# A change to a kernel

A Trainium2 kernel in Tile for eight cores. Each change is traced through the code before it is run; then its result is given, and at the end why.

## The inputs

From the reference program:

~~~python
kernel_name = 'mk_decoder_postln_d1_seqx_r4_565eb8'
~~~

The reference program's inputs, by name, type and shape, before any split over the cores:

~~~text
x: bfloat16 [8, 512, 256]
ctx_1024: bfloat16 [8, 512, 256]
L0_attn_Wq: bfloat16 [256, 256]
L0_attn_bq: bfloat16 [256]
L0_attn_Wk: bfloat16 [256, 64]
L0_attn_bk: bfloat16 [64]
L0_attn_Wv: bfloat16 [256, 64]
L0_attn_bv: bfloat16 [64]
L0_attn_Wo: bfloat16 [256, 256]
L0_attn_bo: bfloat16 [256]
L0_xattn_W_Q: bfloat16 [16, 256, 64]
L0_xattn_W_K: bfloat16 [16, 256, 64]
L0_xattn_W_V: bfloat16 [16, 256, 64]
L0_xattn_W_O: bfloat16 [16, 64, 256]
L0_xattn_b_Q: bfloat16 [16, 64]
L0_xattn_b_K: bfloat16 [16, 64]
L0_xattn_b_V: bfloat16 [16, 64]
L0_xattn_b_O: bfloat16 [256]
L0_ffn_gate_w: bfloat16 [256, 64]
L0_ffn_shared_gate_w: bfloat16 [256, 1]
L0_ffn_shared_gate_up_w: bfloat16 [256, 1024]
L0_ffn_shared_down_w: bfloat16 [512, 256]
L0_ffn_expert_gate_up_w: bfloat16 [64, 256, 256]
L0_ffn_expert_down_w: bfloat16 [64, 128, 256]
~~~

## The kernel

This version passes the check below. Parts that the changes do not touch are left out, as marked.

~~~python
import numpy as np
import concourse.bass as bass
from concourse import mybir
from concourse.libnrt import PhysicalAddress
from concourse.replica_groups import get_dma_mask_from_physical, logical_to_physical_core_id
BF = mybir.dt.bfloat16
F32 = mybir.dt.float32
I32 = mybir.dt.int32
AF = mybir.ActivationFunctionType
ALU = mybir.AluOpType
AX = mybir.AxisListType.X
GROUPS = [list(range(8))]
MAGIC = 12582912.0
_ALL = ("core_a", "core_b", "hbm")
DUMP = None
def input_shard_spec():
    return {
        "x": (_ALL, None, None),
        "ctx_1024": (_ALL, None, None),
        "L0_ffn_expert_gate_up_w": (_ALL, None, None),
        "L0_ffn_expert_down_w": (_ALL, None, None),
    }
def to_first(logical, rank):
    me = logical_to_physical_core_id(logical, 0)
    there = logical_to_physical_core_id(logical - logical % 8 + rank, 0)
    return there, get_dma_mask_from_physical(me, there)
def _constants():
    p = np.arange(128)
    ident = np.eye(128, dtype=np.float32)
    negge = -(p[:, None] >= p[None, :]).astype(np.float32)
    ones = np.ones((128, 128), np.float32)
    neg4k = -4096 * ident
    reset = np.ones((128, 8, 32), np.float32)
    reset[:, :, 0] = 0
    iolo = np.broadcast_to(np.arange(16)[:, None], (16, 8)).reshape(1, 128)
    iohi = np.broadcast_to(np.arange(8)[:, None], (8, 8)).reshape(1, 64)
    dmask = (p[:, None] % 8 == np.arange(8)[None, :]).astype(np.float32)
    lomask = (p[:, None] // 8 == np.arange(16)[None, :]).astype(np.float32)
    e128 = np.broadcast_to((2048 - 128 * np.arange(8))[:, None], (8, 32)).reshape(1, 256)
    own = 128 * np.arange(8)[None, :] + p[:, None] + 128
    pcol = p[:, None].astype(np.float32)
    parts = dict(ident=ident, neg4k=neg4k, negge=negge, ones=ones, dmask=dmask, lomask=lomask,
                 iolo=np.broadcast_to(iolo, (128, 128)), iohi=np.broadcast_to(iohi, (128, 64)))
    parts32 = dict(reset=reset.reshape(128, 256), e128=np.broadcast_to(e128, (128, 256)), own=own, pcol=pcol,
                   ident=ident)
    return parts, parts32
def kernel(tc, ins, outs):
# ... lines 48 to 50 left out
    V, S, G, T, SY = nc.vector, nc.scalar, nc.gpsimd, nc.tensor, nc.sync
    out = outs[0]
    I = lambda n: ins[n]
    with ExitStack() as es:
        cp = es.enter_context(tc.tile_pool(name="const", bufs=1))
        wk = es.enter_context(tc.tile_pool(name="work", bufs=2))
        att = ExitStack()
        apool = att.enter_context(tc.tile_pool(name="attn", bufs=1))
        cur = {"p": apool}
        keep = {"wS", "sgl", "x2r", "x2b", "x2T", "gw", "sgu", "sdn", "egu", "edn", "zeros", "nhalf", "k16", "k32", "io", "eps"}
        pp = att.enter_context(tc.tile_pool(name="probs", bufs=6))
        ps = es.enter_context(tc.tile_pool(name="ps_s", bufs=2, space=bass.MemoryType.PSUM))
        pa = es.enter_context(tc.tile_pool(name="ps_a", bufs=2, space=bass.MemoryType.PSUM))
        pm = es.enter_context(tc.tile_pool(name="ps_m", bufs=2, space=bass.MemoryType.PSUM))
        dr = es.enter_context(tc.tile_pool(name="dram", bufs=1, space=bass.MemoryType.DRAM))
        def ct(name, shape, dt=BF):
            return (cp if name in keep else cur["p"]).tile(shape, dt, name=name)
        def load(name, shape, src, dt=BF, eng=None):
            t = ct(name, shape, dt)
            (eng or SY).dma_start(out=t[:], in_=src)
            return t
        def dump(name, ap):
            if DUMP is not None:
                DUMP(nc, name, ap)
# ... lines 75 to 82 left out
        k16 = ct("k16", [128, n16])
        k32 = ct("k32", [128, n32], F32)
# ... lines 85 to 94 left out
        K16, o = {}, 0
# ... lines 96 to 98 left out
        K32, o = {}, 0
# ... lines 100 to 105 left out
        G.dma_start(out=br[0:4, :].rearrange("g (h c) -> g h c", c=32)[:, :, 0:16],
                    in_=I("L0_attn_bq")[:].rearrange("(h g d) -> g h d", h=4, g=4))
        G.dma_start(out=br[4:5, :].rearrange("g (h c) -> g h c", c=32)[:, :, 0:16],
                    in_=I("L0_attn_bk")[:].rearrange("(g h d) -> g h d", g=1, h=4))
# ... lines 110 to 118 left out
        KT = ct("KT", [128, 16, 512])
# ... lines 120 to 123 left out
        WK = ct("WK", [128, 2, 16, 64])
# ... lines 125 to 127 left out
        WV = ct("WV", [128, 2, 16, 64])
# ... lines 129 to 131 left out
        WQ = ct("WQ", [128, 2, 16, 64])
# ... lines 133 to 136 left out
        WO = load("WO", [128, 8, 256], I("L0_xattn_W_O")[:, :, :].rearrange("(a b) e d -> (b e) a d", b=2))
        bO = load("bO", [128, 256], I("L0_xattn_b_O")[:].partition_broadcast(128), eng=G)
        gw = ct("gw", [128, 2, 65])
# ... lines 140 to 142 left out
        sgu = load("sgu", [128, 2, 1024], I("L0_ffn_shared_gate_up_w")[:, :].rearrange("(a p) n -> p a n", p=128))
        sdn = load("sdn", [128, 4, 256], I("L0_ffn_shared_down_w")[:, :].rearrange("(a p) n -> p a n", p=128))
        SY.dma_start(out=k32[:], in_=d32[:, :])
        SY.dma_start(out=k16[:, 128:], in_=d16[:, 128:])
        egu = load("egu", [128, 8, 2, 256], I("L0_ffn_expert_gate_up_w")[:, :, :].rearrange("e (a p) n -> p e a n", p=128))
        edn = load("edn", [128, 8, 256], I("L0_ffn_expert_down_w")[:, :, :].rearrange("e p n -> p e n"))
        ydram = dr.tile([4096, 256], BF, name="ydram")
        xtab = dr.tile([4096, 256], BF, name="xtab")
        zeros = ct("zeros", [128, 2048])
# ... lines 152 to 154 left out
        eps = ct("eps", [128, 1], F32)
        V.memset(eps[:], 1e-5)
        nhalf = ct("nhalf", [128, 4], F32)
        V.memset(nhalf[:], -0.5)
        def ln_stats(src, name):
            st = wk.tile([128, 6], F32, name=name + "_st")
            V.bn_stats(out=st[:], in_=src)
            mv = wk.tile([128, 2], F32, name=name + "_mv")
            V.bn_aggr(out=mv[:], in_=st[:])
            ve = wk.tile([128, 1], F32, name=name + "_ve")
            V.tensor_scalar(out=ve[:], in0=mv[:, 1:2], scalar1=1e-5, scalar2=None, op0=ALU.add)
            rs = wk.tile([128, 1], F32, name=name + "_rs")
            G.tensor_tensor(out=rs[:], in0=ve[:], in1=nhalf[:, 0:1], op=ALU.pow)
            return mv, rs
        def ln_apply(dst, src, mv, rs):
            V.tensor_scalar(out=dst, in0=src, scalar1=mv[:, 0:1], scalar2=rs[:], op0=ALU.subtract, op1=ALU.mult)
        def layernorm(src, dsts, name):
            mv, rs = ln_stats(src, name)
            for d in dsts:
                ln_apply(d, src, mv, rs)
# ... lines 175 to 184 left out
        VA = ct("VA", [128, 4, 16, 65])
        V.memset(VA[:, :, :, 64:65], 1.0)
        QT = ct("QT", [128, 8, 512])
        Z2 = ct("Z2", [128, 4, 16, 64])
        x2r = ct("x2r", [128, 4, 256], F32)
        x2b = ct("x2b", [128, 4, 256])
        x2T = ct("x2T", [128, 2, 512])
        rl = ct("rl", [128, 2, 4, 16, 1], F32)
        def transpose_in(src, dst, a, pool, act=False):
            t = pool.tile([128, 512], BF, name="m")
            for i in range(4):
                T.transpose(t[:, i * 128:(i + 1) * 128], src[:, i, a * 128:(a + 1) * 128], ident)
            if act:
                S.activation(out=dst[:, a, :], in_=t[:], func=AF.Copy)
            else:
                V.tensor_copy(out=dst[:, a, :], in_=t[:])
        def bias2():
            t = pm.tile([128, 32], BF, name="m")
            T.transpose(t[:], br2[:], ident[0:32, 0:32])
            V.tensor_copy(out=bcol2[:], in_=t[:])
        def q1proj(g, hf, pool, act=False):
            t = pool.tile([128, 256], F32, name="m")
            for a in range(2):
                T.matmul(t[:], wqp[:, a, g, :, :], xT[:, a, hf * 256:(hf + 1) * 256], start=a == 0, stop=a == 1)
            o = qT[:, g, hf * 256:(hf + 1) * 256]
            if act:
                S.activation(out=o, in_=t[:], func=AF.Identity, bias=bcols[:, g:g + 1])
            else:
                V.tensor_scalar(out=o, in0=t[:], scalar1=bcols[:, g:g + 1], scalar2=None, op0=ALU.add)
        def v1proj():
            t = pm.tile([128, 4, 64], F32, name="m")
            for kb in range(4):
                for a in range(2):
                    T.matmul(t[:, kb, :], xT[:, a, kb * 128:(kb + 1) * 128], wv[:, a, :], start=a == 0, stop=a == 1)
            V.tensor_tensor(out=va[:, :, :, 0:16], in0=t[:].rearrange("p k (h d) -> p k h d", h=4),
                            in1=bv[:].rearrange("p (o h d) -> p o h d", o=1, h=4).to_broadcast([128, 4, 4, 16]), op=ALU.add)
        open_ = {}
        def kproj(hp, a, pool):
            if a == 0:
                open_["k", hp] = pool.tile([128, 512], F32, name="m")
            t = open_["k", hp]
            T.matmul(t[:], WK[:, a, 2 * hp:2 * hp + 2, :], cT[:, a, :], start=a == 0, stop=a == 1)
            if a == 1:
                kt = wk.tile([128, 512], BF, name="kt")
                V.tensor_scalar(out=kt[:], in0=t[:], scalar1=bcol2[:, 8 + hp:9 + hp], scalar2=None, op0=ALU.add)
                for h2 in range(2):
                    r = slice(64 * h2, 64 * h2 + 64)
                    G.tensor_copy(out=KT[r, 2 * hp + h2, :], in_=kt[r, :])
        def vproj(kb, hf, a, pool):
            if a == 0:
                open_["v", kb, hf] = pool.tile([128, 512], F32, name="m")
            t = open_["v", kb, hf]
            T.matmul(t[:], cT[:, a, kb * 128:(kb + 1) * 128], WV[:, a, 8 * hf:8 * hf + 8, :], start=a == 0, stop=a == 1)
            if a == 1:
                V.tensor_tensor(out=VA[:, kb, 8 * hf:8 * hf + 8, 0:64], in0=t[:].rearrange("p (h e) -> p h e", e=64),
                                in1=bV[:, hf * 512:(hf + 1) * 512].rearrange("p (h e) -> p h e", e=64), op=ALU.add)
        def qproj(q0, n, part, half, pool):
            m = 512 // n
            if half == 0:
                open_["q", q0, part] = pool.tile([128, m, n], F32, name="m")
            t = open_["q", q0, part]
            for j in range(half * m // 2, (half + 1) * m // 2):
                hp = part * m + j
                for a in range(2):
                    T.matmul(t[:, j, :], WQ[:, a, 2 * hp:2 * hp + 2, :], x1T[:, a, q0:q0 + n], start=a == 0, stop=a == 1)
            if half == 1:
                V.tensor_tensor(out=QT[:, part * m:part * m + m, q0:q0 + n], in0=t[:],
                                in1=bcol2[:, part * m:part * m + m].rearrange("p (j o) -> p j o", o=1).to_broadcast([128, m, n]), op=ALU.add)
        acc1 = {}
        class Step1:
            lag = 0
            def __init__(self, tiles, g, h0):
                self.tiles, self.g, self.h0 = tiles, g, h0
                self.nq, self.nh = 128 * len(tiles), 2 // len(tiles)
            def scores(self):
                q0 = self.tiles[0] * 128
                st = ps.tile([128, self.nh, 4, self.nq], F32, name="s")
                for h in range(self.nh):
                    for kb in range(4):
                        T.matmul(st[:, h, kb, :], kTp[:, self.h0 + h, kb * 128:(kb + 1) * 128], qT[:, self.g, q0:q0 + self.nq], start=True, stop=True)
                self.p = pp.tile([128, self.nh, 4, self.nq], BF, name="p")
                S.activation(out=self.p[:], in_=st[:], func=AF.Exp, scale=0.25, bias=shift[:])
            def values(self):
                if self.g == 0 and self.h0 == 0:
                    for i in self.tiles:
                        acc1[i] = pa.tile([128, 272], F32, name="acc")
                for h in range(self.nh):
                    c = (self.g * 4 + self.h0 + h) * 17
                    for n_, i in enumerate(self.tiles):
                        for kb in range(4):
                            T.matmul(acc1[i][:, c:c + 17], self.p[:, h, kb, n_ * 128:(n_ + 1) * 128], va[:, kb, self.h0 + h, :],
                                     start=kb == 0, stop=kb == 3)
        class Step2:
            lag = 1
            def __init__(self, tiles, hp):
                self.tiles, self.hp = tiles, hp
                self.base = tiles[0] * 128
                self.pieces, o = [], 0
                for kb in range(tiles[-1] + 1):
                    q0 = max(0, kb * 128 - self.base)
                    self.pieces.append((kb, q0, 128 * len(tiles) - q0, o))
                    o += 128 * len(tiles) - q0
                self.o = o
            def scores(self):
                st = ps.tile([128, 2, 512], F32, name="s")
                self.p = p = pp.tile([128, 2, 512], BF, name="p")
# ... lines 291 to 301 left out
            def values(self):
                nt = len(self.tiles)
                per = 2 // nt
                if self.hp % per == 0:
                    acc1["c"] = pa.tile([128, nt, 2 * per, 65], F32, name="acc")
# ... lines 307 to 321 left out
        def sl(i):
            return slice(i * 128, (i + 1) * 128) if isinstance(i, int) else bass.ds(i * 128, 128)
        def kk(i):
            return i if isinstance(i, int) else "loop"
        def row(t, i):
            return t[:, i, :] if isinstance(i, int) else t[:, bass.ds(i, 1), :].rearrange("p o h -> p (o h)")
        def post1a(i):
            a3 = acc1[i][:].rearrange("p (h c) -> p h c", c=17)
            V.reciprocal(out=rl[:, 0, i], in_=a3[:, :, 16:17])
            z = wk.tile([128, 16, 16], BF, name="z1")
            V.tensor_tensor(out=z[:], in0=a3[:, :, 0:16], in1=rl[:, 0, i].to_broadcast([128, 16, 16]), op=ALU.mult)
            post1t(z, i)
        def post1t(z, i):
            zf = z[:].rearrange("p h d -> p (h d)")
            t = pm.tile([128, 2, 128], BF, name="m")
            for a in range(2):
                T.transpose(t[:, a, :], zf[:, a * 128:(a + 1) * 128], ident)
            tmp["zT", kk(i)] = wk.tile([128, 2, 128], BF, name="zT1")
            V.tensor_copy(out=tmp["zT", kk(i)][:], in_=t[:])
        def post1b(i):
            o_ = pm.tile([128, 256], F32, name="m")
            for a in range(2):
                T.matmul(o_[:], tmp["zT", kk(i)][:, a, :], wo[:, a, :], start=a == 0, stop=a == 1)
            pre = wk.tile([128, 256], F32, name="pre")
            V.tensor_tensor(out=pre[:], in0=o_[:], in1=row(xb, i), op=ALU.add)
            tmp["x", kk(i)] = wk.tile([128, 256], BF, name="x1b")
            layernorm(pre[:], [tmp["x", kk(i)][:], row(x1r, i)], "ln1")
            G.tensor_tensor(out=row(x1r, i), in0=row(x1r, i), in1=bO[:], op=ALU.add)
        def post1c(i):
            t = pm.tile([128, 2, 128], BF, name="m")
            for a in range(2):
                T.transpose(t[:, a, :], tmp["x", kk(i)][:, a * 128:(a + 1) * 128], ident)
            V.tensor_copy(out=x1T[:, :, sl(i)], in_=t[:])
        def post2a(i):
            post2t(Z2[:, i, :, :].rearrange("p h e -> p (h e)"), i)
        def post2t(zf, i):
            t = pm.tile([128, 8, 128], BF, name="m")
            for a in range(8):
                T.transpose(t[:, a, :], zf[:, a * 128:(a + 1) * 128], ident)
            tmp["zT", kk(i)] = wk.tile([128, 8, 128], BF, name="zT2")
            V.tensor_copy(out=tmp["zT", kk(i)][:], in_=t[:])
        def post2b(i):
            o_ = pm.tile([128, 256], F32, name="m")
            for a in range(8):
                T.matmul(o_[:], tmp["zT", kk(i)][:, a, :], WO[:, a, :], start=a == 0, stop=a == 7)
            pre = wk.tile([128, 256], F32, name="pre")
            V.tensor_tensor(out=pre[:], in0=o_[:], in1=row(x1r, i), op=ALU.add)
            tmp["pre", kk(i)] = pre[:], *ln_stats(pre[:], "ln1")
        def post2n(i):
            ln_apply(row(x2b, i), *tmp["pre", kk(i)])
        def post2r(i):
            ln_apply(row(x2r, i), *tmp["pre", kk(i)])
        z3T = ct("z3T", [128, 8, 128])
        def post2c(i, act=False):
            t = pm.tile([128, 2, 128], BF, name="m")
            for a in range(2):
                T.transpose(t[:, a, :], row(x2b, i)[:, a * 128:(a + 1) * 128], ident)
            if act:
                S.activation(out=x2T[:, :, sl(i)], in_=t[:], func=AF.Copy)
            else:
                V.tensor_copy(out=x2T[:, :, sl(i)], in_=t[:])
        wS = ct("wS", [128, 8, 4, 8])
        sgl = ct("sgl", [128, 4, 1], F32)
        def gate_l(i):
            lg = tmp["lg", kk(i)] = pm.tile([128, 65], F32, name="m")
            for a in range(2):
                T.matmul(lg[:], x2T[:, a, sl(i)], gw[:, a, :], start=a == 0, stop=a == 1)
        def gate_x(i):
            lg = tmp["lg", kk(i)]
            m8 = wk.tile([128, 8], F32, name="m8")
            V.max(out=m8[:], in_=lg[:, 0:64])
            nm = wk.tile([128, 1], F32, name="nm")
            V.tensor_scalar(out=nm[:], in0=m8[:, 0:1], scalar1=-1.0, scalar2=None, op0=ALU.mult)
            ex = wk.tile([128, 64], F32, name="ex")
            S.activation(out=ex[:], in_=lg[:, 0:64], func=AF.Exp, bias=nm[:])
            mk = wk.tile([128, 64], F32, name="mk")
            V.tensor_scalar(out=mk[:], in0=lg[:, 0:64], scalar1=m8[:, 7:8], scalar2=1.0, op0=ALU.is_ge, op1=ALU.subtract)
            S.activation(out=row(sgl, i), in_=lg[:, 64:65], func=AF.Copy)
            tmp["g", kk(i)] = ex, mk
        def gate_n(i):
            ex, mk = tmp["g", kk(i)]
            sm = wk.tile([128, 1], F32, name="sm")
            V.scalar_tensor_tensor(out=ex[:], in0=mk[:], scalar=1.0, in1=ex[:], op0=ALU.add, op1=ALU.mult, accum_out=sm[:])
            V.reciprocal(out=sm[:], in_=sm[:])
            w = wS[:, :, i, :] if isinstance(i, int) else wS[:, :, bass.ds(i, 1), :].rearrange("p s o e -> p (s o) e")
            V.scalar_tensor_tensor(out=w, in0=ex[:].rearrange("p (s e) -> p s e", s=8), scalar=sm[:],
                                   in1=mk[:].rearrange("p (s e) -> p s e", s=8), op0=ALU.mult, op1=ALU.add)
        def gate_a(i):
            gate_l(i)
            gate_x(i)
            gate_n(i)
        flag = ct("flag", [1, 1], I32)
        ok = ct("ok", [128, 128])
        def in_range(c0, c1):
            r = rl[:].rearrange("p a i h o -> p (a i h o)")[:, c0:c1]
            V.tensor_scalar(out=ok[:, c0:c1], in0=r, scalar1=1e-30, scalar2=None, op0=ALU.is_ge)
            V.scalar_tensor_tensor(out=ok[:, c0:c1], in0=r, scalar=1e25, in1=ok[:, c0:c1], op0=ALU.is_le, op1=ALU.mult)
        def count():
            cnt = wk.tile([128, 1], BF, name="cnt")
            with nc.allow_low_precision("whole numbers up to 128"):
                V.tensor_reduce(out=cnt[:], in_=ok[:], axis=AX, op=ALU.add)
            return cnt
        def check(cnt):
            t = pm.tile([1, 1], F32, name="m")
            T.matmul(t[:], cnt[:], K16["ones"][:, 0:1], start=True, stop=True)
            V.tensor_scalar(out=flag[:], in0=t[:], scalar1=16383.5, scalar2=None, op0=ALU.is_lt)
        def head_max(src, scale):
            mx = apool.tile([128, 1], F32, name="mx")
            V.tensor_reduce(out=mx[:], in_=src, axis=AX, op=ALU.max)
            V.tensor_scalar(out=mx[:], in0=mx[:], scalar1=-scale, scalar2=None, op0=ALU.mult)
            p = apool.tile([128, 512], BF, name="pf")
            S.activation(out=p[:], in_=src, func=AF.Exp, scale=scale, bias=mx[:])
            t = pm.tile([128, 4, 128], BF, name="m")
            for kb in range(4):
                T.transpose(t[:, kb, :], p[:, kb * 128:(kb + 1) * 128], ident)
            pT = apool.tile([128, 4, 128], BF, name="pT")
            V.tensor_copy(out=pT[:], in_=t[:])
            return pT
        def with_row_max(o3):
            zz = apool.tile([128, 16, 16], BF, name="zz")
            with tc.For_i(0, 4) as i:
                with tc.For_i(0, 16) as hd:
                    acc = pm.tile([128, 17], F32, name="m")
                    st = pa.tile([128, 512], F32, name="acc")
# ... lines 446 to 449 left out
                    r = apool.tile([128, 1], F32, name="rf")
# ... lines 451 to 455 left out
            with tc.For_i(0, 8) as hp:
                t = pm.tile([128, 512], F32, name="m")
# ... lines 458 to 460 left out
            ki = apool.tile([128, 512], I32, name="ki")
            G.iota(ki[:], pattern=[[1, 512]], base=0, channel_multiplier=0)
            kf = apool.tile([128, 512], F32, name="kf")
            V.tensor_copy(out=kf[:], in_=ki[:])
            qi = apool.tile([128, 4], I32, name="qi")
            G.iota(qi[:], pattern=[[128, 4]], base=0, channel_multiplier=1)
            qf = apool.tile([128, 4], F32, name="qf")
            V.tensor_copy(out=qf[:], in_=qi[:])
            z2 = apool.tile([128, 16, 64], BF, name="z2")
            with tc.For_i(0, 4) as i:
                hide = apool.tile([128, 512], F32, name="hide")
                V.tensor_scalar(out=hide[:], in0=kf[:], scalar1=qf[:, bass.ds(i, 1)], scalar2=-3e38, op0=ALU.is_gt, op1=ALU.mult)
                with tc.For_i(0, 16) as hd:
                    acc = pm.tile([128, 65], F32, name="m")
                    st = pa.tile([128, 512], F32, name="acc")
                    T.matmul(st[:], QT[:].rearrange("p a q -> p (a q)")[:, bass.ds((hd & 14) * 256 + i * 128, 128)], row(KT, hd), start=True, stop=True)
                    sm_ = apool.tile([128, 512], F32, name="scf")
# ... lines 478 to 481 left out
                    r = apool.tile([128, 1], F32, name="rf2")
# ... lines 483 to 487 left out
                pre = wk.tile([128, 256], F32, name="pre")
# ... lines 489 to 493 left out
        def at(n, f, *a):
            fill.setdefault(n, []).append((f, a))
# ... lines 496 to 503 left out
        def halves(n, f, *a):
            at(n, f, *a, 0, pm)
            at(n + 1, f, *a, 1, pm)
# ... lines 507 to 545 left out
        if True:
# ... lines 547 to 549 left out
            t = pa.tile([128, 32], BF, name="acc")
# ... lines 551 to 554 left out
            tk = pa.tile([128, 512], F32, name="acc")
            for a in range(2):
                T.matmul(tk[:], wkp[:, a, :, :], xT[:, a, :], start=a == 0, stop=a == 1)
            def kpad(h):
                r = slice(32 * h, 32 * h + 32)
                V.tensor_scalar(out=kTp[r, h, :], in0=tk[r, :], scalar1=bcols[r, 4:5], scalar2=None, op0=ALU.add)
# ... lines 561 to 567 left out
            for i in range(4):
                G.tensor_tensor(out=xb[:, i, :], in0=x_sb[:, i, :], in1=bo[:], op=ALU.add)
            io = ct("io", [128, 1024], mybir.dt.int16)
            G.iota(io[:], pattern=[[1, 1024]], base=128, channel_multiplier=0, allow_small_or_imprecise_dtypes=True)
            late = []
            tail = ExitStack()
            for n, s_ in enumerate(steps):
                if n + 2 < len(steps):
                    steps[n + 2].scores()
                if s_.lag:
                    late.append(s_)
                    if len(late) > 2:
                        late.pop(0).values()
                else:
# ... lines 582 to 588 left out
            def heads(a0, a1, pool, name):
                t = pool.tile([128, 8, 128], BF, name=name)
                for a in range(a0, a1):
                    T.transpose(t[:, a, :], z3[:, a * 128:(a + 1) * 128], ident)
                return t
# ... lines 594 to 597 left out
            o3 = ps.tile([128, 256], F32, name="s")[:]
# ... lines 599 to 609 left out
            pre = wk.tile([128, 256], F32, name="pre")
# ... lines 611 to 623 left out
        cur["p"] = es.enter_context(tc.tile_pool(name="moe", bufs=1, reuse_waits="tile"))
# ... lines 625 to 633 left out
        def shared_up(f):
            st = ps.tile([128, 2, 512], F32, name="s")
            for u in range(2):
                for a in range(2):
                    T.matmul(st[:, u, :], sgu[:, a, u * 512 + f * 128:u * 512 + (f + 1) * 128], x2T[:, a, :], start=a == 0, stop=a == 1)
            sg = wk.tile([128, 512], F32, name="sg")
            S.activation(out=sg[:], in_=st[:, 0, :], func=AF.Tanh, scale=0.5)
            return f, st, sg
        def shared_gate(f, st, sg):
            V.scalar_tensor_tensor(out=sg[:], in0=sg[:], scalar=1.0, in1=st[:, 0, :], op0=ALU.add, op1=ALU.mult)
            V.tensor_tensor(out=act_s[:, f, :], in0=st[:, 1, :], in1=sg[:], op=ALU.mult)
        base = ct("base", [128, 4, 256], F32)
        sgs = ct("sgs", [128, 4, 1], F32)
        def shared_out():
            S.activation(out=sgs[:], in_=sgl[:], func=AF.Tanh, scale=0.5)
            V.tensor_scalar(out=sgs[:], in0=sgs[:], scalar1=1.0, scalar2=0.25, op0=ALU.add, op1=ALU.mult)
            for i in range(4):
                t = pm.tile([128, 256], F32, name="m")
                for f in range(4):
                    T.matmul(t[:], act_s[:, f, i * 128:(i + 1) * 128], sdn[:, f, :], start=f == 0, stop=f == 3)
                V.scalar_tensor_tensor(out=base[:, i, :], in0=t[:], scalar=sgs[:, i, :], in1=x2r[:, i, :], op0=ALU.mult, op1=ALU.add)
        late = [shared_up(0), shared_up(1)]
        shared_gate(*late.pop(0))
        mask = ct("mask", [128, 8, 32])
        V.tensor_scalar(out=mask[:], in0=wb[:].rearrange("p q e -> p e q"), scalar1=0.0, scalar2=None, op0=ALU.is_ge)
        shared_gate(*late.pop(0))
        mflat = mask[:].rearrange("p e q -> p (e q)")
        cu = pm.tile([128, 2, 256], F32, name="m")
        T.matmul(cu[:, 0, :], K16["ones"], mflat, start=True, stop=True)
        T.matmul(cu[:, 1, :], K16["negge"], mflat, start=True, stop=False)
        T.matmul(cu[:, 1, :], K16["neg4k"], mflat, start=False, stop=True)
        late = [shared_up(2), shared_up(3)]
        sc = ct("sc", [128, 256], F32)
        V.tensor_tensor_scan(out=sc[:], data0=K32["reset"], data1=cu[:, 0, :], initial=0.0, op0=ALU.mult, op1=ALU.add)
        pos = ct("pos", [128, 8, 32], F32)
        pf = pos[:].rearrange("p e q -> p (e q)")
        V.scalar_tensor_tensor(out=pf, in0=cu[:, 1, :], scalar=4096.0, in1=sc[:], op0=ALU.add, op1=ALU.add)
        key = ct("key", [128, 8, 32], F32)
        kf = key[:].rearrange("p e q -> p (e q)")
        V.tensor_tensor(out=kf, in0=K32["e128"], in1=pf, op=ALU.subtract)
        hi = ct("hi", [128, 8, 32], F32)
        hf_ = hi[:].rearrange("p e q -> p (e q)")
        V.tensor_scalar(out=hf_, in0=pf, scalar1=-7.5, scalar2=0.0625, op0=ALU.add, op1=ALU.mult)
        V.scalar_tensor_tensor(out=kf, in0=pf, scalar=128.0, in1=kf, op0=ALU.is_lt, op1=ALU.mult)
        V.tensor_scalar(out=hf_, in0=hf_, scalar1=MAGIC, scalar2=MAGIC, op0=ALU.add, op1=ALU.subtract)
        L = ct("L", [128, 32], F32)
        V.tensor_reduce(out=L[:], in_=key[:].rearrange("p e q -> p q e"), axis=AX, op=ALU.max)
        hb = ct("hb", [128, 32, 8])
        V.tensor_copy(out=hb[:], in_=hi[:].rearrange("p e q -> p q e"))
        eh = ct("eh", [128, 32], F32)
        V.tensor_scalar(out=eh[:], in0=L[:], scalar1=-1.0 / 128, scalar2=(2048 - 63.5) / 128, op0=ALU.mult, op1=ALU.add)
        lob = ct("lob", [128, 32, 8])
        V.scalar_tensor_tensor(out=lob[:], in0=hi[:].rearrange("p e q -> p q e"), scalar=-16.0,
                               in1=pos[:].rearrange("p e q -> p q e"), op0=ALU.mult, op1=ALU.add)
        V.tensor_scalar(out=eh[:], in0=eh[:], scalar1=MAGIC, scalar2=MAGIC, op0=ALU.add, op1=ALU.subtract)
        ohl = ct("ohl", [128, 32, 16, 8])
        oh = ct("oh", [128, 32, 8, 8])
        rhs = ct("rhs", [128, 4, 32, 64])
        ix = pm.tile([128, 4, 8, 8], F32, name="m")
        NQ = 8
        chh = ct("chh", [128, 32], F32)
        hv = ct("hv", [128, 2, 32, 8])
        def hot_hi(qs):
            V.tensor_tensor(out=oh[:, qs], in0=hb[:, qs].rearrange("p q (o e) -> p q o e", o=1).to_broadcast([128, NQ, 8, 8]),
                            in1=K16["iohi"].rearrange("p (o l e) -> p o l e", o=1, l=8).to_broadcast([128, NQ, 8, 8]), op=ALU.is_equal)
            S.activation(out=rhs[:, 0, qs].rearrange("p q f -> p (q f)"), in_=oh[:, qs].rearrange("p q l e -> p (q l e)"),
                         func=AF.Copy, scale=K32["pcol"])
        hot_hi(slice(0, NQ))
        V.scalar_tensor_tensor(out=chh[:], in0=eh[:], scalar=128.0, in1=L[:], op0=ALU.mult, op1=ALU.add)
        V.tensor_scalar(out=hv[:, 0, :, :], in0=eh[:].rearrange("p (q o) -> p q o", o=1).to_broadcast([128, 32, 8]),
                        scalar1=1.0, scalar2=None, op0=ALU.add)
        V.tensor_scalar(out=hv[:, 1, :, :], in0=chh[:].rearrange("p (q o) -> p q o", o=1).to_broadcast([128, 32, 8]),
                        scalar1=-1.0, scalar2=2048.0, op0=ALU.mult, op1=ALU.add)
        for q0 in range(0, 32, NQ):
            qs = slice(q0, q0 + NQ)
            if q0:
                hot_hi(qs)
            for v in (3, 2):
                (G if v == 3 else V).tensor_tensor(out=rhs[:, v, qs].rearrange("p q (l e) -> p q l e", l=8), in0=oh[:, qs],
                                in1=hv[:, v - 2, qs].rearrange("p q (o e) -> p q o e", o=1).to_broadcast([128, NQ, 8, 8]), op=ALU.mult)
            V.tensor_tensor(out=rhs[:, 1, qs].rearrange("p q (l e) -> p q l e", l=8), in0=oh[:, qs],
                            in1=wb[:, qs].rearrange("p q (o e) -> p q o e", o=1).to_broadcast([128, NQ, 8, 8]), op=ALU.mult)
            V.tensor_tensor(out=ohl[:, qs], in0=lob[:, qs].rearrange("p q (o e) -> p q o e", o=1).to_broadcast([128, NQ, 16, 8]),
                            in1=K16["iolo"].rearrange("p (o l e) -> p o l e", o=1, l=16).to_broadcast([128, NQ, 16, 8]), op=ALU.is_equal)
            for q in range(q0, q0 + NQ):
                T.matmul(ix[:].rearrange("p v l e -> p v (l e)"), ohl[:, q], rhs[:, :, q, :], start=q == 0, stop=q == 31)
        below = ct("below", [128, 8, 32])
        V.tensor_scalar(out=below[:].rearrange("p e q -> p (e q)"), in0=sc[:], scalar1=K32["pcol"], scalar2=None, op0=ALU.is_le)
        rr = ct("rr", [128, 8, 1], F32)
        V.tensor_reduce(out=rr[:], in_=below[:], axis=AX, op=ALU.add)
        rt = ct("rt", [128, 8], F32)
        tf = rr[:].rearrange("p e o -> p (e o)")
        V.tensor_scalar(out=tf, in0=tf, scalar1=31.0, scalar2=None, op0=ALU.min)
        V.tensor_scalar(out=rt[:], in0=tf, scalar1=-1.5, scalar2=0.25, op0=ALU.add, op1=ALU.mult)
        V.tensor_scalar(out=rt[:], in0=rt[:], scalar1=MAGIC, scalar2=MAGIC, op0=ALU.add, op1=ALU.subtract)
        V.scalar_tensor_tensor(out=rt[:], in0=rt[:], scalar=508.0, in1=tf, op0=ALU.mult, op1=ALU.add)
        dm = ct("dm", [128, 32, 8], F32)
        red = ct("red", [128, 32, 1], F32)
        lh2 = ct("lh2", [128, 32, 16])
        ixf = ix[:].rearrange("p v l e -> p (v l) e")
        def collect(v0, v1, pool, name):
            r, n = slice(8 * v0, 8 * v1), 8 * (v1 - v0)
            V.tensor_tensor(out=dm[:, r], in0=ixf[:, r], in1=K16["dmask"].rearrange("p (o e) -> p o e", o=1).to_broadcast([128, n, 8]), op=ALU.mult)
            V.tensor_reduce(out=red[:, r], in_=dm[:, r], axis=AX, op=ALU.add)
            V.tensor_tensor(out=lh2[:, r], in0=red[:, r].to_broadcast([128, n, 16]),
                            in1=K16["lomask"].rearrange("p (o l) -> p o l", o=1).to_broadcast([128, n, 16]), op=ALU.mult)
            t = pool.tile([128, 4, 8], F32, name=name)
            for v in range(v0, v1):
                T.matmul(t[:, v, :], lh2[:, v * 8:(v + 1) * 8, :], K16["dmask"], start=True, stop=True)
            return t
        mt = collect(0, 1, pa, "acc")
        rowi = ct("rowi", [128, 8], I32)
        V.scalar_tensor_tensor(out=rowi[:], in0=mt[:, 0, :], scalar=4.0, in1=rt[:], op0=ALU.mult, op1=ALU.add)
        rr2 = ct("rr2", [128, 8], F32)
        V.scalar_tensor_tensor(out=rr2[:], in0=mt[:, 0, :], scalar=4.0, in1=rt[:], op0=ALU.mult, op1=ALU.add)
        mt = collect(1, 4, pm, "m")
        meta = ct("meta", [128, 4, 8], F32)
        V.tensor_copy(out=meta[:, 1:4, :], in_=mt[:, 1:4, :])
        wh = ct("wh", [128, 8], F32)
        V.tensor_scalar(out=wh[:], in0=meta[:, 1, :], scalar1=0.5, scalar2=None, op0=ALU.mult)
        hc = ct("hc", [128, 8], F32)
        V.scalar_tensor_tensor(out=hc[:], in0=meta[:, 2, :], scalar=128.0, in1=meta[:, 3, :], op0=ALU.mult, op1=ALU.add)
        ish = ct("ish", [128, 8], F32)
        V.tensor_tensor(out=ish[:], in0=hc[:], in1=K32["own"], op=ALU.is_equal)
        V.scalar_tensor_tensor(out=ish[:], in0=ish[:], scalar=-65536.0, in1=rr2[:], op0=ALU.mult, op1=ALU.add)
        scat = ct("scat", [128, 8], I32)
        V.tensor_scalar(out=scat[:], in0=ish[:], scalar1=65536.0, scalar2=None, op0=ALU.add)
        cmb = ct("cmb", [128, 8, 1024])
        xs = ct("xs", [128, 8, 256])
        xsT = ct("xsT", [128, 8, 2, 128])
        oe = ct("oe", [128, 8, 256])
        for e in range(7, -1, -1):
            G.indirect_dma_start(out=xs[:, e, :], out_offset=None, in_=xtab[:],
                                 in_offset=bass.IndirectOffsetOnAxis(ap=rowi[:, e:e + 1], axis=0))
        for e in range(7, -1, -1):
            V.tensor_scalar(out=cmb[:, e, 0:128 * (e + 1)], in0=io[:, 0:128 * (e + 1)], scalar1=hc[:, e:e + 1], scalar2=wh[:, e:e + 1],
                            op0=ALU.is_equal, op1=ALU.mult)
            if e == 6:
                shared_gate(*late[0])
        shared_gate(*late[1])
        tail.close()
# ... lines 775 to 777 left out
        def spread(e1):
            t = pm.tile([128, 2, 2, 128], BF, name="m")
            for k in range(2):
                for a in range(2):
                    T.transpose(t[:, k, a, :], xs[:, e1 - k, a * 128:(a + 1) * 128], ident)
            S.activation(out=xsT[:, 7 - e1:9 - e1], in_=t[:], func=AF.Copy)
        def up(e1):
            gps = pa.tile([128, 2, 2, 128], F32, name="acc")
            for u in range(2):
                for k in range(2):
                    for a in range(2):
                        T.matmul(gps[:, u, k, :], egu[:, e1 - k, a, u * 128:(u + 1) * 128], xsT[:, 7 - e1 + k, a, :], start=a == 0, stop=a == 1)
            sg = wk.tile([128, 256], F32, name="sge")
            gf = gps[:, 0].rearrange("p e c -> p (e c)")
            S.activation(out=sg[:], in_=gf, func=AF.Tanh, scale=0.5)
            V.scalar_tensor_tensor(out=sg[:], in0=sg[:], scalar=1.0, in1=gf, op0=ALU.add, op1=ALU.mult)
            gates[e1] = wk.tile([128, 2, 128], BF, name="ac")
            V.tensor_tensor(out=gates[e1][:].rearrange("p e c -> p (e c)"), in0=gps[:, 1].rearrange("p e c -> p (e c)"), in1=sg[:], op=ALU.mult)
        def down(e1):
            t = pm.tile([128, 2, 256], F32, name="m")
            for k in range(2):
                T.matmul(t[:, k, :], gates[e1][:, k, :], edn[:, e1 - k, :], start=True, stop=True)
            S.activation(out=oe[:, 7 - e1:9 - e1, :], in_=t[:], func=AF.Copy)
        part_ = {}
        def merge(e1, src):
            if src == 7:
                part_[e1] = [ps.tile([128, 2, 512], F32, name="s")]
            t = part_[e1][0]
            for k in range(2):
                for e in (src, src - 1):
                    if e >= e1 - k:
                        T.matmul(t[:, k, 0:256], cmb[:, e, (e1 - k) * 128:(e1 - k + 1) * 128], oe[:, 7 - e, :], start=e == 7, stop=e == e1 - k)
            if src == e1:
                for k in range(2):
                    h = e1 - k
                    V.tensor_copy(out=yh[:, 7 - h, :], in_=t[:, k, 0:256])
                    sc_ = G.indirect_dma_start(out=ydram[:], out_offset=bass.IndirectOffsetOnAxis(ap=scat[:, h:h + 1], axis=0),
                                               in_=yh[:, 7 - h, :], in_offset=None, bounds_check=4095, oob_is_err=False)
                    for q in scs:
                        tc.declare_no_dep(sc_.ins, q.ins, reason="rows are disjoint")
                    scs.append(sc_)
        spread(7)
        up(7)
        spread(5)
        up(5)
        spread(3)
        down(7)
        up(3)
        merge(7, 7)
# ... lines 827 to 841 left out
        t = ps.tile([128, 512], F32, name="s")
        for r in range(18):
            T.matmul(t[:], ident, yh[:, 6:8, :].rearrange("p e h -> p (e h)"), start=True, stop=True)
        ya = ct("ya", [128, 8, 4, 256])
        fin = ct("fin", [128, 4, 256])
# ... lines 847 to 850 left out
        with tc.collective(replica_groups=GROUPS, shared_outs=[ya[:], fall[:]], sems=8) as cc:
            ns = []
            for i in range(4):
                ns.append(cc.remote_dma_broadcast_einops(ya[:, :, i], yin[:, i * 256:(i + 1) * 256], remote_sem=cc.sems[i], rearrange="R (S p) f -> S p R f"))
                for q in scs:
                    tc.add_manual_dep(cc.last_trigger.ins, q.ins.name,
                                      mybir.DependencyInfo(mybir.DependencyClass.Sync, mybir.DependencyReason.DATA), reason="scattered rows")
            norm = []
            def send(i):
                b, mv, rs = norm[i]
                V.reciprocal(out=rs[:], in_=rs[:])
                ln_apply(fin[:, i], b, mv, rs)
            for i in range(4):
                cc.wait_inc(cc.sems[i], ns[i], acquire=[ya[:, :, i]])
                t = pa.tile([128, 256], F32, name="acc")
# ... lines 866 to 869 left out
                st = wk.tile([128, 6], F32, name="l3s")
                V.bn_stats(out=st[:], in_=b)
                if i:
                    send(i - 1)
                mv = wk.tile([128, 2], F32, name="l3m")
                V.bn_aggr(out=mv[:], in_=st[:])
                rs = wk.tile([128, 1], F32, name="l3r")
                S.activation(out=rs[:], in_=mv[:, 1:2], func=AF.Sqrt, bias=eps[:])
                norm.append((b, mv, rs))
            send(3)
            for arm in tc.SwitchCoreId([mybir.EngineType.Pool, mybir.EngineType.SP], n=128):
                rank = arm.logical % 8
# ... lines 882 to 896 left out
~~~

## The check

Each version is built for the chip and then run in the instruction-level simulator with its race detector on. The run must end, and the outputs must be finite and agree with the reference within bounds. A version can fail by a data race, a semaphore race, a deadlock, NaN or inf, wrong values, a read of memory that it has not written, or a refusal by the build. The simulator fills memory that was never written with NaN and refuses most reads of bytes that still belong to an earlier tile. Tile gives a tile its slot at its first write; tiles of one tag take their slots in the order in which the code first writes them, while other ready work may be reordered; a deadlock over slots is found when the kernel is built. The race detector takes semaphore waits and drains, with what follows from them, as order. Queue order serves between TensorE's matmuls and transposes, except in the row-tile case below; on another engine it does not order a compute instruction's write after an earlier compute instruction's read, whatever the distance. It also counts as data races, when nothing orders them, two engines on one PSUM bank and 32-partition quadrant, reads included; two matmuls from different row tiles of one tiling mode into one bank and quadrant; and two Pool instructions in which different Q7 cores both read or both write the same 16 partitions, the cores being counted from each operand's start partition. A wait on an engine's compute instruction covers its earlier compute instructions. Most reads of SBUF or PSUM bytes last written under another tensor's name are refused, padding included.

## Change 1, to the kernel above

~~~diff
--- before.py
+++ after.py
@@ -6,6 +6,7 @@
 BF = mybir.dt.bfloat16
 F32 = mybir.dt.float32
 I32 = mybir.dt.int32
+FP = mybir.dt.float16
 AF = mybir.ActivationFunctionType
 ALU = mybir.AluOpType
 AX = mybir.AxisListType.X
@@ -33,10 +34,10 @@
     reset = np.ones((128, 8, 32), np.float32)
     reset[:, :, 0] = 0
     iolo = np.broadcast_to(np.arange(16)[:, None], (16, 8)).reshape(1, 128)
-    iohi = np.broadcast_to(np.arange(8)[:, None], (8, 8)).reshape(1, 64)
+    iohi = np.broadcast_to(16 * np.arange(8)[:, None], (8, 8)).reshape(1, 64)
     dmask = (p[:, None] % 8 == np.arange(8)[None, :]).astype(np.float32)
     lomask = (p[:, None] // 8 == np.arange(16)[None, :]).astype(np.float32)
-    e128 = np.broadcast_to((2048 - 128 * np.arange(8))[:, None], (8, 32)).reshape(1, 256)
+    e128 = np.broadcast_to((2040.5 - 128 * np.arange(8))[:, None], (8, 32)).reshape(1, 256)
     own = 128 * np.arange(8)[None, :] + p[:, None] + 128
     pcol = p[:, None].astype(np.float32)
     parts = dict(ident=ident, neg4k=neg4k, negge=negge, ones=ones, dmask=dmask, lomask=lomask,
@@ -569,6 +570,8 @@
                 G.tensor_tensor(out=xb[:, i, :], in0=x_sb[:, i, :], in1=bo[:], op=ALU.add)
             io = ct("io", [128, 1024], mybir.dt.int16)
             G.iota(io[:], pattern=[[1, 1024]], base=128, channel_multiplier=0, allow_small_or_imprecise_dtypes=True)
+            dmf = ct("dmf", [128, 8], FP)
+            G.tensor_copy(out=dmf[:], in_=K16["dmask"])
             late = []
             tail = ExitStack()
             for n, s_ in enumerate(steps):
@@ -640,7 +643,11 @@
             S.activation(out=sg[:], in_=st[:, 0, :], func=AF.Tanh, scale=0.5)
             return f, st, sg
         def shared_gate(f, st, sg):
+            shared_gate1(f, st, sg)
+            shared_gate2(f, st, sg)
+        def shared_gate1(f, st, sg):
             V.scalar_tensor_tensor(out=sg[:], in0=sg[:], scalar=1.0, in1=st[:, 0, :], op0=ALU.add, op1=ALU.mult)
+        def shared_gate2(f, st, sg):
             V.tensor_tensor(out=act_s[:, f, :], in0=st[:, 1, :], in1=sg[:], op=ALU.mult)
         base = ct("base", [128, 4, 256], F32)
         sgs = ct("sgs", [128, 4, 1], F32)
@@ -653,64 +660,51 @@
                     T.matmul(t[:], act_s[:, f, i * 128:(i + 1) * 128], sdn[:, f, :], start=f == 0, stop=f == 3)
                 V.scalar_tensor_tensor(out=base[:, i, :], in0=t[:], scalar=sgs[:, i, :], in1=x2r[:, i, :], op0=ALU.mult, op1=ALU.add)
         late = [shared_up(0), shared_up(1)]
-        shared_gate(*late.pop(0))
+        shared_gate1(*late[0])
         mask = ct("mask", [128, 8, 32])
         V.tensor_scalar(out=mask[:], in0=wb[:].rearrange("p q e -> p e q"), scalar1=0.0, scalar2=None, op0=ALU.is_ge)
-        shared_gate(*late.pop(0))
+        shared_gate2(*late.pop(0))
         mflat = mask[:].rearrange("p e q -> p (e q)")
         cu = pm.tile([128, 2, 256], F32, name="m")
         T.matmul(cu[:, 0, :], K16["ones"], mflat, start=True, stop=True)
         T.matmul(cu[:, 1, :], K16["negge"], mflat, start=True, stop=False)
         T.matmul(cu[:, 1, :], K16["neg4k"], mflat, start=False, stop=True)
-        late = [shared_up(2), shared_up(3)]
+        late.append(shared_up(2))
         sc = ct("sc", [128, 256], F32)
         V.tensor_tensor_scan(out=sc[:], data0=K32["reset"], data1=cu[:, 0, :], initial=0.0, op0=ALU.mult, op1=ALU.add)
         pos = ct("pos", [128, 8, 32], F32)
         pf = pos[:].rearrange("p e q -> p (e q)")
-        V.scalar_tensor_tensor(out=pf, in0=cu[:, 1, :], scalar=4096.0, in1=sc[:], op0=ALU.add, op1=ALU.add)
+        V.scalar_tensor_tensor(out=pf, in0=cu[:, 1, :], scalar=4088.5, in1=sc[:], op0=ALU.add, op1=ALU.add)
         key = ct("key", [128, 8, 32], F32)
         kf = key[:].rearrange("p e q -> p (e q)")
-        V.tensor_tensor(out=kf, in0=K32["e128"], in1=pf, op=ALU.subtract)
-        hi = ct("hi", [128, 8, 32], F32)
-        hf_ = hi[:].rearrange("p e q -> p (e q)")
-        V.tensor_scalar(out=hf_, in0=pf, scalar1=-7.5, scalar2=0.0625, op0=ALU.add, op1=ALU.mult)
-        V.scalar_tensor_tensor(out=kf, in0=pf, scalar=128.0, in1=kf, op0=ALU.is_lt, op1=ALU.mult)
-        V.tensor_scalar(out=hf_, in0=hf_, scalar1=MAGIC, scalar2=MAGIC, op0=ALU.add, op1=ALU.subtract)
+        G.tensor_tensor(out=kf, in0=K32["e128"], in1=pf, op=ALU.subtract)
+        hb = ct("hb", [128, 32, 8], FP)
+        V.tensor_scalar(out=hb[:], in0=pos[:].rearrange("p e q -> p q e"), scalar1=16 * MAGIC, scalar2=16 * MAGIC, op0=ALU.add, op1=ALU.subtract)
+        lob = ct("lob", [128, 32, 8], FP)
+        V.scalar_tensor_tensor(out=lob[:], in0=pos[:].rearrange("p e q -> p q e"), scalar=7.5, in1=hb[:], op0=ALU.add, op1=ALU.subtract)
         L = ct("L", [128, 32], F32)
-        V.tensor_reduce(out=L[:], in_=key[:].rearrange("p e q -> p q e"), axis=AX, op=ALU.max)
-        hb = ct("hb", [128, 32, 8])
-        V.tensor_copy(out=hb[:], in_=hi[:].rearrange("p e q -> p q e"))
-        eh = ct("eh", [128, 32], F32)
-        V.tensor_scalar(out=eh[:], in0=L[:], scalar1=-1.0 / 128, scalar2=(2048 - 63.5) / 128, op0=ALU.mult, op1=ALU.add)
-        lob = ct("lob", [128, 32, 8])
-        V.scalar_tensor_tensor(out=lob[:], in0=hi[:].rearrange("p e q -> p q e"), scalar=-16.0,
-                               in1=pos[:].rearrange("p e q -> p q e"), op0=ALU.mult, op1=ALU.add)
-        V.tensor_scalar(out=eh[:], in0=eh[:], scalar1=MAGIC, scalar2=MAGIC, op0=ALU.add, op1=ALU.subtract)
-        ohl = ct("ohl", [128, 32, 16, 8])
-        oh = ct("oh", [128, 32, 8, 8])
-        rhs = ct("rhs", [128, 4, 32, 64])
-        ix = pm.tile([128, 4, 8, 8], F32, name="m")
+        ohl = ct("ohl", [128, 32, 16, 8], FP)
+        oh = ct("oh", [128, 32, 8, 8], FP)
+        rhs = ct("rhs", [128, 3, 32, 64], FP)
+        ix = pm.tile([128, 3, 8, 8], F32, name="m")
         NQ = 8
-        chh = ct("chh", [128, 32], F32)
-        hv = ct("hv", [128, 2, 32, 8])
+        hv = ct("hv", [128, 32, 8], FP)
         def hot_hi(qs):
             V.tensor_tensor(out=oh[:, qs], in0=hb[:, qs].rearrange("p q (o e) -> p q o e", o=1).to_broadcast([128, NQ, 8, 8]),
                             in1=K16["iohi"].rearrange("p (o l e) -> p o l e", o=1, l=8).to_broadcast([128, NQ, 8, 8]), op=ALU.is_equal)
             S.activation(out=rhs[:, 0, qs].rearrange("p q f -> p (q f)"), in_=oh[:, qs].rearrange("p q l e -> p (q l e)"),
                          func=AF.Copy, scale=K32["pcol"])
         hot_hi(slice(0, NQ))
-        V.scalar_tensor_tensor(out=chh[:], in0=eh[:], scalar=128.0, in1=L[:], op0=ALU.mult, op1=ALU.add)
-        V.tensor_scalar(out=hv[:, 0, :, :], in0=eh[:].rearrange("p (q o) -> p q o", o=1).to_broadcast([128, 32, 8]),
-                        scalar1=1.0, scalar2=None, op0=ALU.add)
-        V.tensor_scalar(out=hv[:, 1, :, :], in0=chh[:].rearrange("p (q o) -> p q o", o=1).to_broadcast([128, 32, 8]),
-                        scalar1=-1.0, scalar2=2048.0, op0=ALU.mult, op1=ALU.add)
+        V.scalar_tensor_tensor(out=kf, in0=pf, scalar=120.5, in1=kf, op0=ALU.is_lt, op1=ALU.mult)
+        V.tensor_reduce(out=L[:], in_=key[:].rearrange("p e q -> p q e"), axis=AX, op=ALU.max)
+        V.tensor_scalar(out=hv[:], in0=L[:].rearrange("p (q o) -> p q o", o=1).to_broadcast([128, 32, 8]),
+                        scalar1=-1.0, scalar2=2176.0, op0=ALU.mult, op1=ALU.add)
         for q0 in range(0, 32, NQ):
             qs = slice(q0, q0 + NQ)
             if q0:
                 hot_hi(qs)
-            for v in (3, 2):
-                (G if v == 3 else V).tensor_tensor(out=rhs[:, v, qs].rearrange("p q (l e) -> p q l e", l=8), in0=oh[:, qs],
-                                in1=hv[:, v - 2, qs].rearrange("p q (o e) -> p q o e", o=1).to_broadcast([128, NQ, 8, 8]), op=ALU.mult)
+            G.tensor_tensor(out=rhs[:, 2, qs].rearrange("p q (l e) -> p q l e", l=8), in0=oh[:, qs],
+                            in1=hv[:, qs].rearrange("p q (o e) -> p q o e", o=1).to_broadcast([128, NQ, 8, 8]), op=ALU.mult)
             V.tensor_tensor(out=rhs[:, 1, qs].rearrange("p q (l e) -> p q l e", l=8), in0=oh[:, qs],
                             in1=wb[:, qs].rearrange("p q (o e) -> p q o e", o=1).to_broadcast([128, NQ, 8, 8]), op=ALU.mult)
             V.tensor_tensor(out=ohl[:, qs], in0=lob[:, qs].rearrange("p q (o e) -> p q o e", o=1).to_broadcast([128, NQ, 16, 8]),
@@ -727,9 +721,9 @@
         V.tensor_scalar(out=rt[:], in0=tf, scalar1=-1.5, scalar2=0.25, op0=ALU.add, op1=ALU.mult)
         V.tensor_scalar(out=rt[:], in0=rt[:], scalar1=MAGIC, scalar2=MAGIC, op0=ALU.add, op1=ALU.subtract)
         V.scalar_tensor_tensor(out=rt[:], in0=rt[:], scalar=508.0, in1=tf, op0=ALU.mult, op1=ALU.add)
-        dm = ct("dm", [128, 32, 8], F32)
-        red = ct("red", [128, 32, 1], F32)
-        lh2 = ct("lh2", [128, 32, 16])
+        dm = ct("dm", [128, 24, 8], F32)
+        red = ct("red", [128, 24, 1], F32)
+        lh2 = ct("lh2", [128, 24, 16], FP)
         ixf = ix[:].rearrange("p v l e -> p (v l) e")
         def collect(v0, v1, pool, name):
             r, n = slice(8 * v0, 8 * v1), 8 * (v1 - v0)
@@ -737,27 +731,24 @@
             V.tensor_reduce(out=red[:, r], in_=dm[:, r], axis=AX, op=ALU.add)
             V.tensor_tensor(out=lh2[:, r], in0=red[:, r].to_broadcast([128, n, 16]),
                             in1=K16["lomask"].rearrange("p (o l) -> p o l", o=1).to_broadcast([128, n, 16]), op=ALU.mult)
-            t = pool.tile([128, 4, 8], F32, name=name)
+            t = pool.tile([128, 3, 8], F32, name=name)
             for v in range(v0, v1):
-                T.matmul(t[:, v, :], lh2[:, v * 8:(v + 1) * 8, :], K16["dmask"], start=True, stop=True)
+                T.matmul(t[:, v, :], lh2[:, v * 8:(v + 1) * 8, :], dmf[:], start=True, stop=True)
             return t
         mt = collect(0, 1, pa, "acc")
         rowi = ct("rowi", [128, 8], I32)
         V.scalar_tensor_tensor(out=rowi[:], in0=mt[:, 0, :], scalar=4.0, in1=rt[:], op0=ALU.mult, op1=ALU.add)
         rr2 = ct("rr2", [128, 8], F32)
         V.scalar_tensor_tensor(out=rr2[:], in0=mt[:, 0, :], scalar=4.0, in1=rt[:], op0=ALU.mult, op1=ALU.add)
-        mt = collect(1, 4, pm, "m")
-        meta = ct("meta", [128, 4, 8], F32)
-        V.tensor_copy(out=meta[:, 1:4, :], in_=mt[:, 1:4, :])
+        mt = collect(1, 3, pm, "m")
+        shared_gate(*late.pop(0))
+        late.append(shared_up(3))
         wh = ct("wh", [128, 8], F32)
-        V.tensor_scalar(out=wh[:], in0=meta[:, 1, :], scalar1=0.5, scalar2=None, op0=ALU.mult)
+        V.tensor_scalar(out=wh[:], in0=mt[:, 1, :], scalar1=0.5, scalar2=None, op0=ALU.mult)
         hc = ct("hc", [128, 8], F32)
-        V.scalar_tensor_tensor(out=hc[:], in0=meta[:, 2, :], scalar=128.0, in1=meta[:, 3, :], op0=ALU.mult, op1=ALU.add)
+        V.tensor_copy(out=hc[:], in_=mt[:, 2, :])
         ish = ct("ish", [128, 8], F32)
         V.tensor_tensor(out=ish[:], in0=hc[:], in1=K32["own"], op=ALU.is_equal)
-        V.scalar_tensor_tensor(out=ish[:], in0=ish[:], scalar=-65536.0, in1=rr2[:], op0=ALU.mult, op1=ALU.add)
-        scat = ct("scat", [128, 8], I32)
-        V.tensor_scalar(out=scat[:], in0=ish[:], scalar1=65536.0, scalar2=None, op0=ALU.add)
         cmb = ct("cmb", [128, 8, 1024])
         xs = ct("xs", [128, 8, 256])
         xsT = ct("xsT", [128, 8, 2, 128])
@@ -765,13 +756,16 @@
         for e in range(7, -1, -1):
             G.indirect_dma_start(out=xs[:, e, :], out_offset=None, in_=xtab[:],
                                  in_offset=bass.IndirectOffsetOnAxis(ap=rowi[:, e:e + 1], axis=0))
-        for e in range(7, -1, -1):
-            V.tensor_scalar(out=cmb[:, e, 0:128 * (e + 1)], in0=io[:, 0:128 * (e + 1)], scalar1=hc[:, e:e + 1], scalar2=wh[:, e:e + 1],
-                            op0=ALU.is_equal, op1=ALU.mult)
-            if e == 6:
-                shared_gate(*late[0])
-        shared_gate(*late[1])
-        tail.close()
+        def combine(e1):
+            for e in (e1, e1 - 1):
+                V.tensor_scalar(out=cmb[:, e, 0:128 * (e + 1)], in0=io[:, 0:128 * (e + 1)], scalar1=hc[:, e:e + 1], scalar2=wh[:, e:e + 1],
+                                op0=ALU.is_equal, op1=ALU.mult)
+        combine(7)
+        V.scalar_tensor_tensor(out=ish[:], in0=ish[:], scalar=-65536.0, in1=rr2[:], op0=ALU.mult, op1=ALU.add)
+        scat = ct("scat", [128, 8], I32)
+        V.tensor_scalar(out=scat[:], in0=ish[:], scalar1=65536.0, scalar2=None, op0=ALU.add)
+        for g_ in late:
+            shared_gate(*g_)
         yh = ct("yh", [128, 8, 256])
         scs = []
         gates = {}
@@ -818,11 +812,14 @@
                     scs.append(sc_)
         spread(7)
         up(7)
+        combine(5)
         spread(5)
         up(5)
+        combine(3)
         spread(3)
         down(7)
         up(3)
+        combine(1)
         merge(7, 7)
         down(5)
         spread(1)
@@ -839,6 +836,7 @@
         merge(1, 3)
         merge(1, 1)
         shared_out()
+        tail.close()
         t = ps.tile([128, 512], F32, name="s")
         for r in range(18):
             T.matmul(t[:], ident, yh[:, 6:8, :].rearrange("p e h -> p (e h)"), start=True, stop=True)
@@ -867,10 +865,10 @@
                     T.matmul(t[:], ident, ya[:, r, i], start=r == 0, stop=r == 7)
                 b = base[:, i, :]
                 V.tensor_tensor(out=b, in0=t[:], in1=b, op=ALU.add)
+                if i:
+                    send(i - 1)
                 st = wk.tile([128, 6], F32, name="l3s")
                 V.bn_stats(out=st[:], in_=b)
-                if i:
-                    send(i - 1)
                 mv = wk.tile([128, 2], F32, name="l3m")
                 V.bn_aggr(out=mv[:], in_=st[:])
                 rs = wk.tile([128, 1], F32, name="l3r")
~~~

### Trace

1. The diff, in order.
 - `FP` is float16. `iohi` becomes 16 times its old values, and `e128` falls by 7.5.
 - `dmf`, an fp16 [128, 8] copy of `dmask`, is made through `ct` beside `io`.
 - `shared_gate` is split in two, and the calls around `late` are reordered (PSUM tag "s", work tag "sg").
 - `pos` is shifted by -7.5; `hb`, `lob`, `ohl`, `oh`, `rhs`, `hv` become fp16; `hi`, `eh`, `chh` go; `rhs` and `ix` have three planes.
 - `dm`, `red`, `lh2` shrink to 24 rows; `collect` multiplies by `dmf`; `meta` goes.
 - `cmb` is filled in pairs by `combine`; `scat` comes later; `tail.close()` moves after `shared_out()`; `send(i - 1)` moves ahead of `bn_stats`.

2. Does the shifted position give the same high digit? For a selected token, `cu[:, 1]` holds minus a suffix count minus 4096, so `pos` is now the old position less 7.5. 16 * MAGIC is 201326592, or 1.5 * 2^27, where the fp32 spacing is 16. Position 0 gives -7.5 and rounds to 0; 15 gives 7.5 and 0; 16 gives 8.5 and 16; 127 gives 119.5 and 112. Half-integers never lie on a tie at 8 mod 16. `hb` is thus 16 times the old digit, matching the new `iohi`, exact in bf16 and fp16. `lob` is pos + 7.5 - hb, 0 to 15. Unselected tokens sit at 4096 or more; multiples of 16 there are exact in fp16 and match no column. The digits agree.

3. Keys: 2040.5 - 128e - (pos - 7.5) = 2048 - 128e - pos, as before. The test against 120.5 admits 119.5 (position 127) and rejects 120.5 (position 128). `hv` = 2176 - L = 128(e + 1) + pos, which the old code assembled as 128 * hv0 + hv1. The largest live value is 1151, exact in fp16, and 2176 for an empty token is also exact. `hc` can therefore be copied straight from plane 2.

4. Do the three planes line up? `ix` is [128, 3, 8, 8] fp32, 768 bytes, inside one bank. `rhs[:, :, q, :]` is [128, 3, 64] and `ohl[:, q]` has 128 columns. `collect(0, 1)` uses rows 0:8 and `collect(1, 3)` rows 8:24 with n = 16; `t` is [128, 3, 8], and planes 1 and 2 are written before `mt` is read. `rhs` planes are written by ScalarE (0), VectorE (1) and GpSimd (2), all before the matmul of that q; the last trip covers q 24 to 31. Weights come from at most one selected entry and survive fp16 apart from very small ones. Operands of each matmul are both fp16. GpSimd's new work (`key`, plane 2, `dmf`) touches SBUF only, as the Trainium skill's PSUM page requires, since it says GpSimd cannot reach PSUM.

5. Can the slots deadlock? Tag "s" has two: up(0) slot 0, up(1) slot 1. Both halves of gate 0 precede `shared_up(2)`, which takes slot 0. `late` is then [1, 2]; gate 1 is popped before `shared_up(3)` takes slot 1. The loop `for g_ in late` gates 2 and 3 before `merge(7, 7)` needs a slot. "sg" follows the same order. Tag "m": `cu` slot 0, `ix` slot 1, `mt` of `collect(1, 3)` slot 0 after `sc` and `pf` have read `cu`, `spread(7)` slot 1 after `ix` is read, `spread(5)` slot 0 after `wh` and `hc`. No cycle appears.

6. Is every `cmb` strip ready? `combine(7)` writes 7 and 6; 5, 3 and 1 follow, all written before `merge(7, 7)` in the text. Widths 128(e + 1) match what merge indexes. `scat` is written before the first scatter. In the last section, `send(i - 1)` reads `norm[i - 1]`, whose tiles are complete, before the next ones are created; two buffers suffice.

7. What does moving `tail.close()` alter? The stack's contents are in left-out lines, so nothing is charged to that move.

8. Where does `dmf` live? `ct` reads `(cp if name in keep else cur["p"]).tile(...)`. `keep` lists "io", "k16", "zeros" and others, but not "dmf", and the diff does not edit it. At that point the printed code has `cur = {"p": apool}`, and `apool` was entered on the separate stack `att`. `dmf` therefore belongs to "attn", although its neighbour `io` goes to "const".

9. Is it read after that pool's lifetime? Its readers are `T.matmul(t[:, v, :], lh2[...], dmf[:], ...)` in `collect`, after `cur["p"]` becomes the pool "moe" with `reuse_waits="tile"`. The other visible attention-phase `ct` tiles the MoE section reads, `x2r`, `x2T`, `sgl`, `io`, `k16` among them, are in `keep`. That pattern implies `att` ends before "moe" begins, so its bytes are handed to MoE tiles. The close itself is in left-out lines. If it is there, `dmf`'s 16 bytes per partition are free for another tile while three matmuls still read them.

10. Does something cover those bytes in time? MoE tiles before the first `collect` come to roughly 40 KiB (`ohl` 8, `rhs` 12, `oh` 4, `base` 4 and smaller ones), while `dmf` is first written after several large attention tiles. The overlay may come only from a later tile such as `cmb` or `ya`, which would leave the value intact. Exact addresses cannot be formed here, so the suspicion stays open.

11. Weighing: arithmetic, shapes and slots close. The one access without a closing line is the read of `dmf`, a tile of the attention pool, in the MoE phase. The forecast is a read of memory no longer belonging to that tile, with a pass possible if the pool's bytes are still untouched.

Verdict before the run: it reads memory that it has not written, or goes out of bounds (chance of passing: 40 in 100).

### Result

The version deadlocked.

~~~text
concourse.bass_interp.DeadlockException: Deadlock detected!
Core 0, ins I-2013, BassTilePoolBoundary (release boundary of pool attn) from kernel.py::626 deadlocked waiting for instruction I-2153, InstMatmult from kernel.py::736 to complete in instruction I-2013
Core 0, ins I-2013, BassTilePoolBoundary (release boundary of pool attn) from kernel.py::626 deadlocked waiting for instruction I-2154, InstMatmult from kernel.py::736 to complete in instruction I-2013
Core 0, ins I-2013, BassTilePoolBoundary (release boundary of pool attn) from kernel.py::626 deadlocked waiting for instruction I-3293, BassTileRelease from test.py::544 to start in instruction I-2013
Core 0, ins I-2014, BassTilePoolBoundary (alloc boundary of pool moe) from kernel.py::627 deadlocked waiting for instruction I-2013, BassTilePoolBoundary (release boundary of pool attn) from kernel.py::626 to start in instruction I-2014
Core 0, ins I-2019, InstRemoteDMABroadcastHostgenTriggerAnt from kernel.py::629 deadlocked waiting for instruction I-2014, BassTilePoolBoundary (alloc boundary of pool moe) from kernel.py::627 to complete in instruction I-2019
Core 0, ins I-2020, InstRegisterAlu from kernel.py::629 deadlocked waiting for instruction I-2019, InstRemoteDMABroadcastHostgenTriggerAnt from kernel.py::629 to start in instruction I-2020
Core 0, ins I-2021, InstRemoteDMABroadcastHostgenTriggerAnt from kernel.py::630 deadlocked waiting for instruction I-2014, BassTilePoolBoundary (alloc boundary of pool moe) from kernel.py::627 to complete in instruction I-2021
Core 
~~~

## Trying a fix

Steps 8 and 9 locate the fault: `dmf` lives in "attn". Release boundary I-2013 waits for matmuls I-2153 and I-2154, whose `lh2` is a "moe" tile behind I-2014, which waits for I-2013. `dmf` needs the lasting pool. The message is cut after I-2021.

~~~diff
--- before.py
+++ after.py
@@ -59,5 +59,5 @@
         apool = att.enter_context(tc.tile_pool(name="attn", bufs=1))
         cur = {"p": apool}
-        keep = {"wS", "sgl", "x2r", "x2b", "x2T", "gw", "sgu", "sdn", "egu", "edn", "zeros", "nhalf", "k16", "k32", "io", "eps"}
+        keep = {"wS", "sgl", "x2r", "x2b", "x2T", "gw", "sgu", "sdn", "egu", "edn", "zeros", "nhalf", "k16", "k32", "io", "eps", "dmf"}
         pp = att.enter_context(tc.tile_pool(name="probs", bufs=6))
         ps = es.enter_context(tc.tile_pool(name="ps_s", bufs=2, space=bass.MemoryType.PSUM))
~~~

With `dmf` in "const", the "attn" release no longer waits for the matmuls in `collect`, so the ring is gone. The pool grows by 16 bytes per partition before padding, beside a `dmask` source that is already kept. The slot order and arithmetic traced in steps 2 to 6 hold. The remaining risk is a second fault hidden by the deadlock, above all from the moved `tail.close()`, whose contents are left out. Chance of passing: 85 in 100.

The patched version passed the check.

The run confirms that moving `dmf` to "const" lets the build finish and the outputs agree; the patched version was not run on a chip. The patch cures the fault for the check and gives up no part of the change, only a small slot in "const" for the whole kernel. Making `dmf` with `ct` after `cur["p"]` becomes "moe" is another place, untested. The run does not test the moved `tail.close()` alone.

## Why change 1 failed

The rule is Tile's own: a tile's release depends on all its accessors, and a pool's release boundary waits for them, even for readers traced after it. The message shows that boundary holding the next pool's allocation. Before the change, the matmuls in `collect` read `K16["dmask"]`, part of `k16`, which is in `keep` and so in "const"; no reader in `collect` held "attn".

On a chip. The build stops while the instructions are being ordered, so no program exists and nothing reaches a chip.

The trace in hindsight. Steps 8 and 9 found the fault's lines. Step 9 then assumed that closing the pool frees the 16 bytes while the matmuls still read them, but a late reader delays the release instead of reading foreign bytes. Step 10's question of bytes and overlays therefore could not decide the case. With `lh2` printed as a `ct` tile made after `cur["p"]` became "moe", the cycle could be drawn; only where "attn" closes is not printed, and `keep` implied it.

Step 5 asked about deadlock only for the rotating tags "s", "sg" and "m", and left out the pool boundaries. The passing run bears out its order of slots. Step 11's forecast rests on the assumption of step 9, and its statement that the slots close repeats the omission of step 5.

To carry over. When a change creates a tile through a helper that picks the pool by name, check which pool it lands in and whether any reader or writer of it is traced after a later pool takes over. If that access depends on the later pool's tiles, directly or through other instructions, and that pool waits for the first one's release, Tile's release rule makes it a build deadlock, not a stale read.
